# A change to a kernel

A Trainium2 kernel in raw Bass for eight cores. Each change is traced through the code before it is run; then its result is given, and at the end why.

## The inputs

From the reference program:

~~~python
kernel_name = 'mk_vit_tower_postln_d2_tok_img1024_r4_f86a9c'
~~~

The reference program's inputs, by name, type and shape, before any split over the cores:

~~~text
x: float32 [32, 3, 96, 96]
L0_tok_W: float32 [256, 768]
L0_tok_b: float32 [256]
L0_tok_cls_token: float32 [1, 1, 256]
L0_tok_pos_embedding: float32 [1, 37, 256]
L0_attn_q_heads: float32 [256, 256]
L0_attn_k_heads: float32 [256, 256]
L0_attn_v_heads: float32 [256, 256]
L0_attn_output_proj: float32 [256, 256]
L0_ffn_Wr: float32 [8, 256]
L0_ffn_We: float32 [8, 256, 256]
L1_attn_w_q: float32 [16, 64, 256]
L1_attn_w_k: float32 [16, 64, 256]
L1_attn_w_v: float32 [16, 64, 256]
L1_attn_w_o: float32 [1024, 256]
L1_ffn_w_gate: float32 [1024, 256]
L1_ffn_w_up: float32 [1024, 256]
L1_ffn_w_down: float32 [256, 1024]
~~~

## The kernel

This version passes the check below. Parts that the changes do not touch are left out, as marked.

~~~python
from contextlib import ExitStack
import numpy as np
import concourse.bass as bass
from concourse import mybir
F32 = mybir.dt.float32
F32R = mybir.dt.float32r
BF16 = mybir.dt.bfloat16
U32 = mybir.dt.uint32
ALU = mybir.AluOpType
ACT = mybir.ActivationFunctionType
AX = mybir.AxisListType
B, SIDE, PATCH, CH = 32, 96, 16, 3
CORES, PAIRS = 8, 2
PER_SIDE = SIDE // PATCH
S = PER_SIDE * PER_SIDE + 1
IMG = B // CORES // PAIRS
IMAGES = PAIRS * IMG
SLOT = 64
GT = SLOT * (IMG - 1) + S
T = IMAGES * S
TS = IMAGES * SLOT
D = 256
PD = CH * PATCH * PATCH
KP = PD // 128
KD = D // 128
# ... lines 26 to 30 left out
KO = W1 // 128
# ... lines 32 to 34 left out
KF = FF // 128
EPS = 1e-5
# ... lines 37 to 45 left out
ROWS = IMG * CAP
# ... lines 47 to 50 left out
ROUND = 1.5 * 2.0 ** 23
C_MASK, C_BEFORE = 128, 128 + S
# ... lines 53 to 56 left out
C_CLS = C_POS + KD * S
# ... lines 58 to 61 left out
FILLINGS = (
    ("tok", 0, 0), ("tok", 1, 1), ("k0", 0, 3), ("q0", 0, 2), ("s0", 0, 4, 5), ("s0", 1, 6, 7), ("v0", 0, 0),
    ("pt0", 0, 2, 3), ("pt0", 1, 4, 5), ("o0", 0, 7), ("o0", 1, 0), ("y0", 0, 1), ("t0", 0, 2), ("y0", 1, 6), ("t0", 1, 3),
    ("h1t", 0, 4), ("h1t", 1, 5), ("logit", 0, 7), ("logit", 1, 0), ("acc", 0, 2), ("acc", 1, 3), ("place", 0, 1),
    ("xs", 0, 4, 5), ("ye", 0, 6), ("ye", 1, 7), ("gt", 0, 0), ("gt", 1, 1), ("wsum", 0, 4),
# ... lines 67 to 76 stand in the diff
    ctx = ExitStack()
    with ctx:
        def sb(name, shape, dt=F32):
            return ctx.enter_context(nc.sbuf_tensor(name, shape, dt))
        def of_pairs(name, shape, dt=F32):
            return [sb(f"{name}_{g}", shape, dt) for g in range(PAIRS)]
        def sem(name):
            return ctx.enter_context(nc.semaphore(name))
        cst = sb("cst", [128, C_ALL])
        ident = cst[:, 0:128]
        mask_f = cst[0:GT, C_MASK:C_MASK + S]
# ... lines 88 to 91 left out
        pos_t = cst[:, C_POS:C_POS + KD * S].rearrange("p (k s) -> p k s", k=KD)
# ... lines 93 to 97 left out
        mask_b = sb("mask_b", [GT, S], BF16)
        ones = sb("ones", [128, 128])
        ones_b = sb("ones_b", [128, 128], BF16)
        few_ones = sb("few_ones", [128, 32], BF16)
        spare = sb("spare", [128, 1])
# ... lines 103 to 108 stand in the diff
        q1 = space_xw[:, 0:8 * T].rearrange("p (k t) -> p k t", k=8)
        k1 = space_xw[:, 8 * T:16 * T].rearrange("p (k t) -> p k t", k=8)
        space_w0 = sb("space_w0", [128, KD * 4 * D])
# ... lines 112 to 117 left out
        space_vo = sb("space_vo", [128, KD * W1 + KO * D])
        v1w_raw, o1w_raw = space_vo[:, 0:KD * W1], space_vo[:, KD * W1:KD * W1 + KO * D]
# ... lines 120 to 122 left out
        o1w_t = o1w_raw.rearrange("p (k n) -> p k n", k=KO)
# ... lines 124 to 130 left out
        wmean = sb("wmean", [128, 3])
        winv = sb("winv", [128, 3])
        gu_sq = sb("gu_sq", [128, 1])
        gu_size = sb("gu_size", [128, 1])
        h0t = sb("h0t", [128, KD, TS])
        q0, k0_of = sb("q0", [128, KD, T]), sb("k0_of", [128, 2, KD, T])
        v0 = sb("v0", [128, IMAGES, HP, 2 * (D0 + 1)])
        p = [sb(f"p_{b}", [GT, 16, SLOT]) for b in range(2)]
        pt = sb("pt", [GT, 16, 2 * SLOT])
# ... lines 140 to 142 left out
        rsum = of_pairs("rsum", [GT, H])
        o0 = of_pairs("o0", [GT, D])
        o0t = of_pairs("o0t", [128, KD, GT])
        h1 = of_pairs("h1", [GT, D])
        h1t = of_pairs("h1t", [128, KD, GT])
        slot_of = sb("slot_of", [GT, PAIRS, E, CAP])
        spread = sb("spread", [GT, PAIRS, E, PLACES])
        spread_t = of_pairs("spread_t", [128, 2, GT])
        xs = sb("xs", [128, PAIRS, KD, E, PLACES])
        ys = of_pairs("ys", [128, 2, D])
# ... lines 153 to 163 left out
        gates = sb("gates", [GT, PAIRS, E])
        h3 = of_pairs("h3", [GT, D])
        h2 = of_pairs("h2", [GT, D])
# ... lines 167 to 174 stand in the diff
        xscale = of_pairs("xscale", [GT, 1])
        xstep2 = of_pairs("xstep2", [GT, 1])
        hstep = of_pairs("hstep", [GT, 1])
        hstep127 = of_pairs("hstep127", [GT, 1])
        hleast = of_pairs("hleast", [GT, 1])
        xqt = of_pairs("xqt", [128, KD, GT], BF16)
        relu, hid, hidr, xr, z2 = [], [], [], [], []
        for space in (space_qk1, space_vo):
# ... lines 183 to 185 left out
            xr.append(space[0:GT, 3072:3328])
            z2.append(space[0:GT, 3328:3584])
        hmax = of_pairs("hmax", [GT, 1])
        hsize = of_pairs("hsize", [GT, 1])
        hscale = of_pairs("hscale", [GT, 1])
        ystep = of_pairs("ystep", [GT, 1])
        xgu = of_pairs("xgu", [GT, 1])
        yunit = of_pairs("yunit", [GT, 1])
        hqt = of_pairs("hqt", [128, KF, GT], BF16)
        res = of_pairs("res", [128, D])
        stats = of_pairs("stats", [GT, 4, 6])
        mv = of_pairs("mv", [GT, 4, 2])
        var_eps = of_pairs("var_eps", [GT, 4])
        rstd = of_pairs("rstd", [GT, 4])
# ... lines 200 to 206 stand in the diff
        v1w_hi_ready, v1w_lo_ready = sem("v1w_hi_ready"), sem("v1w_lo_ready")
        whole_h2t, h2t_ready = sem("whole_h2t"), sem("h2t_ready")
        o1t_ready = sem("o1t_ready")
        nmax_ready, p_exp = [sem("nmax0_ready"), sem("nmax1_ready")], [sem("p0_exp"), sem("p1_exp")]
        psums_ready, pshare_ready, p_shared = sem("psums_ready"), sem("pshare_ready"), sem("p_shared")
        pt_even, pt_odd = [sem("pt0_even"), sem("pt1_even")], [sem("pt0_odd"), sem("pt1_odd")]
        ys_ready = [sem("ys0_ready"), sem("ys1_ready")]
        spread_ready = sem("spread_ready")
        out_done = sem("out_done")
        pos_ready = sem("pos_ready")
        ones_ready, ones_b_ready = sem("ones_ready"), sem("ones_b_ready")
        tables_ready = sem("tables_ready")
        v0_ones = sem("v0_ones")
        wabs_ready, wmean_ready = sem("wabs_ready"), sem("wmean_ready")
# ... lines 221 to 230 stand in the diff
        esum_ready, share_ready = sem("esum_ready"), sem("share_ready")
        gate1_ready, gate2_ready = sem("gate1_ready"), sem("gate2_ready")
        cmax_ready, cmax127_ready, xstep_ready, xscale_ready = sem("cmax_ready"), sem("cmax127_ready"), sem("xstep_ready"), sem("xscale_ready")
        hstep127_ready, hleast_ready = sem("hstep127_ready"), sem("hleast_ready")
        xstep2_ready, hstep_ready = sem("xstep2_ready"), sem("hstep_ready")
        xr_ready = sem("xr_ready")
# ... lines 237 to 242 stand in the diff
        def half_banks(kind, n):
            b = BANKS_OF[kind, n][0]
            return psum[0:GT, b:b + 2, 0:4 * PAIRS * S].rearrange("p j (x s) -> p j x s", s=S)
        def score_rows(b):
            return p[b][:, :, 0:S].rearrange("p (z x) s -> p z x s", z=2)
        def drained_when(kind, n):
            if kind == "k0":
                return drained[kind], 2
            if kind in ("v0", "xs"):
# ... lines 252 to 257 stand in the diff
                return h2_ready, n + 1
            if kind == "gu":
                return (relu_ready, hid_ready)[n % 2], n // 2 + 1
            if kind == "wsum":
                return wmean_ready, n + 1
            if kind == "ot1":
                return o1t_ready, 2 * n + 2
            return drained[kind], n + 1
        claimed = []
        holders = {i: [] for i in range(8)}
        def claim(pe, kind, n=0):
            want = FILLINGS[len(claimed)]
            assert want[0:2] == (kind, n), f"{kind} {n} out of order"
            claimed.append((kind, n))
            for held in dict.fromkeys(h for i in want[2:] for h in holders[i]):
                if held[0] in ("pt0", "pt1"):
                    pe.wait_ge(pt_even[int(held[0][2])], held[1] + 1)
                    pe.wait_ge(pt_odd[int(held[0][2])], held[1] + 1)
                else:
                    pe.wait_ge(*drained_when(*held))
            for i in want[2:]:
                holders[i] = [(kind, n)]
            return bank_of(kind, n)
        def image(g, a):
            n = IMG * g + a
            return slice(n * S, n * S + S)
        def side(a, n=S):
            return slice(SLOT * a, SLOT * a + n)
        def packed(x):
            return x.rearrange("p (i s) -> p i s", s=SLOT)[:, :, 0:S]
        def tokens(g):
            return slice(g * IMG * SLOT, g * IMG * SLOT + GT)
        def rows(ps, n, width=GT):
            return ps[:, 0:n * width].rearrange("p (k t) -> p k t", k=n)
# ... lines 292 to 305 left out
        def _(sp):
# ... lines 307 to 310 left out
            for i, kind in ((1, "k0"), (0, "q0")):
                c = slice(i * D, (i + 1) * D)
                sp.dma_start(qk0w_t[:, :, c], qk0w[:, :, c]).then_inc(w_in[kind], 16)
# ... lines 314 to 323 left out
            sp.dma_start(ff_raw[2][:, :], wd).then_inc(w_in["down"], 16)
# ... lines 325 to 330 left out
        def _(pe):
            def mm(o, l, r, first=True, last=True):
                return nc.tensor.matmul(o, l, r, start=first, stop=last)
# ... lines 334 to 359 left out
            def project0(kind, at):
                ps = claim(pe, kind)
                pe.wait_ge(w_in[kind], 16)
# ... lines 363 to 368 left out
                last.then_inc(full[kind], 1)
# ... lines 370 to 381 left out
            def masks(layer, b):
                kind = f"s{layer}"
# ... lines 384 to 406 left out
            def p_flip(layer, b):
                kind = f"pt{layer}"
# ... lines 409 to 417 left out
                last.then_inc(full[kind], 1)
# ... lines 419 to 443 left out
            def out0(g):
# ... lines 445 to 448 left out
                last.then_inc(full["y0"], 1)
# ... lines 450 to 465 left out
            def places():
# ... lines 467 to 469 left out
                mm(ps[0:GT, 0:PAIRS * E], before_b[:, :], chosen[:, :, :].rearrange("p g e -> p (g e)")).then_inc(full["place"], 1)
# ... lines 471 to 479 left out
            def spread_flip(g):
                ps = claim(pe, "gt", g)
                pe.wait_ge(spread_ready, IMG)
                flip(ps, spread[:, g, :, :].rearrange("p e x -> p (e x)"), 2).then_inc(full["gt"], 1)
            def experts(g):
# ... lines 485 to 495 left out
                last.then_inc(full["ye"], 1)
            def combine(g):
# ... lines 498 to 501 left out
                last.then_inc(full["acc"], 1)
            def h2_flip(g):
# ... lines 504 to 506 left out
                pe.wait_ge(h2_ready, g + 1)
                flip(ps, h2[g], KD).then_inc(full["h2t"], 1)
# ... lines 509 to 518 left out
            def project1(f):
                ps = claim(pe, "qk1", f)
                pe.wait_ge(w_in["qk1a" if f < 4 else "qk1b"], 16)
                if f == 0:
                    pe.wait_ge(whole_h2t, PAIRS)
                for m in range(2):
                    for k in range(KD):
                        c = (2 * f + m) * 128
                        last = mm(ps[:, m * T:(m + 1) * T].rearrange("p (i s) -> p i s", s=S), qk1w_t[:, k, c:c + 128],
                                  packed(h2t[:, k, :]), k == 0, k == KD - 1)
                last.then_inc(full["qk1"], 1)
            def mix1(b):
                claim(pe, "ot1", b)
                pe.wait_ge(pt_even[1], b + 1)
                pe.wait_ge(pt_odd[1], b + 1)
                for g in range(PAIRS):
                    pe.wait_ge(drained["v1"], 2 * g + b + 1)
                    for i in range(4):
                        for z in range(2):
                            for a in range(IMG):
                                k, y = 2 * z + i // 2, i % 2
                                c = (PAIRS * k + g) * S
                                h = 8 * b + i + 4 * z
# ... lines 542 to 560 stand in the diff
                    keep_warm(WARM_NORM, ps)
                pe.wait_ge(xr_ready, g + 1)
                flip(ps, xr[g], KD).then_inc(full["xqt"], 1)
            def gate_up(g, u):
                ps = claim(pe, "gu", 4 * g + u)
# ... lines 566 to 569 left out
                for k in range(KD):
                    last = mm(ps[0:GT, :], xqt[g][:, k, :], w[:, k, (u // 2) * 512:(u // 2) * 512 + 512], k == 0, k == KD - 1)
                last.then_inc(full["gu"], 1)
            def hidr_flip(g, u):
                ps = claim(pe, "hqt", 2 * g + u)
# ... lines 575 to 578 left out
                flip(ps, hidr[g][:, 512 * u:512 * u + 512], 4).then_inc(full["hqt"], 1)
            def down(g):
                ps = claim(pe, "down", g)
# ... lines 582 to 588 stand in the diff
                ps = claim(pe, "wsum", i)
                pe.wait_ge(ones_ready, 1)
                pe.wait_ge(wabs_ready, 2 * i + 2)
                for half in range(2):
                    last = mm(ps[:, 0:1], ones[:, :], wabs[:, 2 * i + half:2 * i + half + 1], half == 0, half == 1)
                last.then_inc(full["wsum"], 1)
            pe.wait_ge(ones_b_ready, 2)
            warm_up()
            embed()
# ... lines 598 to 604 stand in the diff
            scores0(1)
            values0()
            p_flip(0, 0)
# ... lines 608 to 645 left out
            scores1(1)
            p_flip(1, 0)
            values1(1, 0)
# ... lines 649 to 664 stand in the diff
            xr_flip(1)
            keep_warm(2, banks[6])
            for u in GU_ORDER[1]:
                gate_up(1, u)
            keep_warm(8, banks[6])
            hidr_flip(0, 0)
# ... lines 671 to 679 stand in the diff
            def copy(o, i, scale=1.0):
                return nc.scalar.activation(o, i, ACT.Copy, scale=scale)
            def keep_q0():
                act.wait_ge(full["q0"], 1)
                copy(q0[:, :, :], rows(bank_of("q0"), KD, T), D0 ** -0.5).then_inc(drained["q0"], 1)
            def keep_v0(t):
                act.wait_ge(full["v0"], 1)
                act.wait_ge(v0_ones, 1)
                r = side(t, SLOT)
                copy(v0[r, :, :, t * (D0 + 1):t * (D0 + 1) + D0],
                     bank_of("v0")[r, :].rearrange("p (i h d) -> p i h d", i=IMAGES, h=HP)).then_inc(drained["v0"], 1)
            def exponentials(layer, b):
                act.wait_ge(drained[f"s{layer}"], b + 1)
                nc.scalar.activation(p[b][:, :, 0:S], p[b][:, :, 0:S], ACT.Exp).then_inc(p_exp[layer], 1)
            def keep_pt(layer, b):
                act.wait_ge(full[f"pt{layer}"], b + 1)
                copy(pt_of(b, 0), pt_ps(layer, b, 0)).then_inc(pt_even[layer], 1)
            def keep_o0t(g):
                act.wait_ge(full["t0"], g + 1)
                copy(o0t[g][:, :, :], rows(bank_of("t0", g), KD)).then_inc(drained["t0"], 1)
            def keep_h1t(g):
                act.wait_ge(full["h1t"], g + 1)
                copy(h1t[g][:, :, :], rows(bank_of("h1t", g), KD)).then_inc(drained["h1t"], 1)
            def keep_xs():
                act.wait_ge(full["xs"], 1)
                act.wait_ge(rest_ready, 2)
                copy(xs_of(0), xs_ps(0)).then_inc(drained["xs"], 1)
            def keep_spread(g):
                act.wait_ge(full["gt"], g + 1)
                copy(spread_t[g][:, :, :], rows(bank_of("gt", g), 2)).then_inc(drained["gt"], 1)
            def keep_ys():
                act.wait_ge(full["ye"], 1)
                copy(ys[0][:, :, :], bank_of("ye", 0).rearrange("p (u d) -> p u d", u=2)).then_inc(ys_ready[0], 1)
            def keep_h2t(g):
                act.wait_ge(full["h2t"], g + 1)
                ps = rows(bank_of("h2t", g), KD)
                copy(h2t[:, :, tokens(g)], ps).then_inc(whole_h2t, 1)
                copy(h2t_hi[g][:, :, :], ps).then_inc(drained["h2t"], 1)
# ... lines 718 to 722 left out
            def keep_v1(g, u):
                act.wait_ge(full["v1"], 2 * g + u + 1)
                ps = bank_of("v1", 2 * g + u)
                copy(v1[g][:, 512 * u:512 * u + 512], ps[0:GT, :]).then_inc(drained["v1"], 1)
            def keep_o1t(b):
                act.wait_ge(full["ot1"], b + 1)
                act.wait_ge(rest_ready, 4)
                copy(o1t_of(b, 0), ot1_ps(b, 0)).then_inc(o1t_ready, 1)
            def v1w_high(j):
                act.wait_ge(w_in["v1"], 16)
                c = slice(1024 * j, 1024 * j + 1024)
                copy(v1w_part[0][:, c], v1w_raw[:, c]).then_inc(v1w_hi_ready, 1)
# ... lines 735 to 737 left out
            def size_sum(i, half):
                act.wait_ge(w_in[("gate", "up", "down")[i]], 16)
# ... lines 740 to 742 left out
            def ternary_round(i, half):
                act.wait_ge(winv_ready, i + 1)
                x = ff_raw[i][:, 1024 * half:1024 * half + 1024]
                nc.scalar.activation(x, x, ACT.Identity, scale=winv[:, i:i + 1], bias=magic_t[:, :]).then_inc(wround, 1)
            def relu_gate(g, half):
                act.wait_ge(full["gu"], 4 * g + GU_ORDER[g].index(2 * half) + 1)
                nc.scalar.activation(relu[g][:, half, :], bank_of("gu", 4 * g + 2 * half)[0:GT, :], ACT.Relu).then_inc(relu_ready, 1)
# ... lines 750 to 752 left out
            def round_h(g, half):
                act.wait_ge(hscale_ready, g + 1)
                act.wait_ge(hid_ready, 2 * g + half + 1)
# ... lines 756 to 764 stand in the diff
            exponentials(0, 1)
            keep_pt(0, 0)
            keep_pt(0, 1)
# ... lines 768 to 804 left out
            ternary_round(1, 1)
            keep_o1t(0)
            keep_pt(1, 1)
# ... lines 808 to 824 stand in the diff
                for k in range(KD):
                    dve.wait_ge(full["tok"], k + 1)
                    nc.vector.tensor_tensor(packed(h0t[:, k, :]), bank_of("tok", k)[:, 0:T].rearrange("p (i s) -> p i s", s=S),
                                            pos_t[:, k:k + 1, :].to_broadcast([128, IMAGES, S]), ALU.add).then_inc(drained["tok"], 1)
            def keep_k0_of(par):
                dve.wait_ge(full["k0"], 1)
                nc.vector.tensor_scalar(k0_of[:, par, :, :], rows(bank_of("k0"), KD, T), half_of[:, par:par + 1], None,
                                        ALU.mult).then_inc(drained["k0"], 1)
            def keep_v0(t):
                dve.wait_ge(full["v0"], 1)
                r = side(t, SLOT)
                nc.vector.tensor_copy(v0[r, :, :, t * (D0 + 1):t * (D0 + 1) + D0],
                                      bank_of("v0")[r, :].rearrange("p (i h d) -> p i h d", i=IMAGES, h=HP)).then_inc(drained["v0"], 1)
            def row_max(layer, b):
                dve.wait_ge(full[f"s{layer}"], b + 1)
                nc.vector.tensor_reduce(nmax[b][:, :, :], half_banks(f"s{layer}", b), AX.X, ALU.max, negate=True).then_inc(nmax_ready[layer], 1)
                dve.wait_ge(nmax_ready[layer], b + 1)
                nc.vector.tensor_tensor(score_rows(b), half_banks(f"s{layer}", b),
                                        nmax[b][:, :, :].unsqueeze(3).to_broadcast([GT, 2, 8, S]), ALU.add).then_inc(drained[f"s{layer}"], 1)
# ... lines 844 to 846 left out
            def share_rows(b):
                dve.wait_ge(p_exp[1], b + 1)
                nc.vector.tensor_reduce(psums[b][:, :], p[b][:, :, 0:S], AX.X, ALU.add).then_inc(psums_ready, 1)
# ... lines 850 to 852 left out
                nc.vector.tensor_tensor(p[b][:, :, 0:S], p[b][:, :, 0:S], pshare[b][:, :].unsqueeze(2).to_broadcast([GT, 16, S]),
                                        ALU.mult).then_inc(p_shared, 1)
            def normalise0(g):
                dve.wait_ge(full["o0"], g + 1)
                ps = bank_of("o0", g)[0:GT, 0:H * (D0 + 1)].rearrange("p (h d) -> p h d", h=H)
                nc.vector.reciprocal(rsum[g][:, :], ps[:, :, D0]).then_inc(rsum_ready, 1)
                dve.wait_ge(rsum_ready, g + 1)
# ... lines 860 to 877 stand in the diff
                variance(g, 0, bank_of("y0", g)[0:GT, 0:D])
            def norm0_back(g):
                standardise(g, 0, h1[g][:, :], bank_of("y0", g)[0:GT, 0:D]).then_inc(h1_ready, 1)
# ... lines 881 to 883 left out
            def h2t_low(g):
                dve.wait_ge(drained["h2t"], g + 1)
                nc.vector.tensor_tensor(h2t_lo[g][:, :, :], h2t[:, :, tokens(g)], h2t_hi[g][:, :, :].bitcast(F32),
                                        ALU.subtract).then_inc(h2t_ready, 1)
            def v1w_low(j):
                c = slice(1024 * j, 1024 * j + 1024)
                dve.wait_ge(v1w_hi_ready, j + 1)
                nc.vector.tensor_tensor(v1w_part[1][:, c], v1w_raw[:, c], v1w_part[0][:, c].bitcast(F32), ALU.subtract).then_inc(v1w_lo_ready, 1)
            def keep_ys():
                dve.wait_ge(full["ye"], 2)
                nc.vector.tensor_copy(ys[1][:, :, :], bank_of("ye", 1).rearrange("p (u d) -> p u d", u=2)).then_inc(ys_ready[1], 1)
            def keep_o1t(b):
                dve.wait_ge(full["ot1"], b + 1)
                nc.vector.tensor_copy(o1t_of(b, 1), ot1_ps(b, 1)).then_inc(o1t_ready, 1)
            def choose_top(g):
                dve.wait_ge(full["logit"], g + 1)
                dve.nop(nofuse=True)
                nc.vector.max(top[:, g, :], bank_of("logit", g)[0:GT, 0:E]).then_inc(top_ready, 1)
            def choose_places(g):
                dve.wait_ge(top_ready, g + 1)
                dve.nop(nofuse=True)
                nc.vector.max_index(top_at[:, g, :], top[:, g, :], bank_of("logit", g)[0:GT, 0:E]).then_inc(drained["logit"], 1)
            def choose_rows():
                nc.vector.tensor_tensor(gap[:, :], top[:, :, 1], top[:, :, 0], ALU.subtract).then_inc(gap_ready, 1)
# ... lines 908 to 913 left out
                nc.vector.tensor_tensor(chosen[:, :, :], onehot[:, :, 0, :], onehot[:, :, 1, :], ALU.add).then_inc(chosen_ready, 1)
            def gate_sums():
# ... lines 916 to 918 left out
                nc.vector.tensor_scalar(esum[:, :], egap[:, :], 1.0, None, ALU.add).then_inc(esum_ready, 1)
                nc.vector.tensor_tensor(gate1[:, :, :], onehot[:, :, 1, :], over_experts(egap), ALU.mult).then_inc(gate1_ready, 1)
# ... lines 921 to 923 left out
                nc.vector.tensor_tensor(gate2[:, :, :], gate1[:, :, :], onehot[:, :, 0, :], ALU.add).then_inc(gate1_ready, 1)
                dve.wait_ge(share_ready, 1)
                dve.wait_ge(gate1_ready, 2)
                nc.vector.tensor_tensor(gates[:, :, :], gate2[:, :, :], over_experts(share), ALU.mult).then_inc(gate2_ready, 1)
            def slots():
                dve.wait_ge(full["place"], 1)
                place = bank_of("place")[0:GT, 0:PAIRS * E].rearrange("p (g e) -> p g e", g=PAIRS)
                nc.vector.tensor_tensor(slot_of[:, :, :, :], place.unsqueeze(3).to_broadcast([GT, PAIRS, E, CAP]),
                                        place_of.unsqueeze(1).unsqueeze(1).to_broadcast([GT, PAIRS, E, CAP]), ALU.is_equal).then_inc(drained["place"], 1)
            def spread_gates():
                dve.wait_ge(gate2_ready, 1)
                dve.wait_ge(drained["place"], 1)
                dve.wait_ge(rest_ready, 1)
                for a in range(IMG):
                    nc.vector.tensor_tensor(spread[side(a), :, :, CAP * a:CAP * a + CAP], slot_of[side(a), :, :, :],
                                            gates[side(a), :, :].unsqueeze(3).to_broadcast([S, PAIRS, E, CAP]), ALU.mult).then_inc(spread_ready, 1)
            def norm1_front(g):
                dve.wait_ge(full["acc"], g + 1)
# ... lines 942 to 969 stand in the diff
            def hidden(g, half):
                dve.wait_ge(full["gu"], 4 * g + GU_ORDER[g].index(2 * half + 1) + 1)
                dve.wait_ge(relu2_ready, 2 * g + half + 1)
                nc.vector.tensor_tensor(hid[g][:, half, :], relu[g][:, half, :], bank_of("gu", 4 * g + 2 * half + 1)[0:GT, :], ALU.mult).then_inc(hid_ready, 1)
            def hidden_size(g):
                dve.wait_ge(hid_ready, 2 * g + 2)
                nc.vector.tensor_reduce(hmax[g][:, :], hid[g].rearrange("p u n -> p (u n)"), AX.X, ALU.max,
                                        apply_absolute_value=True).then_inc(hmax_ready, 1)
            def h_scale(g):
                dve.wait_ge(hmax_ready, g + 1)
                dve.wait_ge(hleast_ready, g + 1)
                nc.vector.tensor_scalar(hsize[g][:, :], hmax[g][:, :], 1.0 / 127.0, hleast[g][:, :], ALU.mult, ALU.max).then_inc(hsize_ready, 1)
                dve.wait_ge(hsize_ready, g + 1)
                nc.vector.reciprocal(hscale[g][:, :], hsize[g][:, :]).then_inc(hscale_ready, 1)
            def round_h(g, half):
                dve.wait_ge(hscale_ready, g + 1)
                c = slice(half * 512, half * 512 + 512)
                nc.vector.tensor_scalar(hidr[g][:, c], hid[g][:, half, :], hscale[g][:, :], ROUND, ALU.mult, ALU.add).then_inc(hidr_ready_v, 1)
# ... lines 988 to 1006 stand in the diff
            def ternary_mean(i):
                dve.wait_ge(full["wsum"], i + 1)
                nc.vector.tensor_scalar(wmean[:, i:i + 1], bank_of("wsum", i)[:, 0:1], 1.0 / (D * FF), EPS, ALU.mult, ALU.max).then_inc(wmean_ready, 1)
            def ternary_inverse(i):
                dve.wait_ge(wmean_ready, i + 1)
                nc.vector.reciprocal(winv[:, i:i + 1], wmean[:, i:i + 1]).then_inc(winv_ready, 1)
            def gu_sizes():
# ... lines 1014 to 1020 stand in the diff
                dve.wait_ge(wclip, i + 1)
                nc.vector.tensor_scalar(wq[:, i, :], wq[:, i, :], -1.0, None, ALU.max).then_inc(wq_ready, 1)
            nc.vector.memset(few_ones[:, :], 1.0).then_inc(ones_b_ready, 1)
            nc.vector.memset(ones_b[:, :], 1.0).then_inc(ones_b_ready, 1)
# ... lines 1025 to 1030 stand in the diff
                nc.vector.memset(v0[side(t), :, :, c:c + 1], 1.0).then_inc(v0_ones, 1)
            dve.wait_ge(w_in["const"], 16)
            for k in range(KD):
                nc.vector.tensor_scalar(pos_t[:, k, 1:S], pos_t[:, k, 1:S], tokb_t[:, k:k + 1], None, ALU.add).then_inc(pos_ready, 1)
                nc.vector.tensor_scalar(pos_t[:, k, 0:1], pos_t[:, k, 0:1], cls_t[:, k:k + 1], None, ALU.add).then_inc(pos_ready, 1)
            nc.vector.tensor_copy(ident_b[:, :], ident).then_inc(tables_ready, 1)
            nc.vector.tensor_copy(before_b[:, :], before_f).then_inc(tables_ready, 1)
            nc.vector.tensor_copy(mask_b[:, :], mask_f).then_inc(tables_ready, 1)
# ... lines 1039 to 1042 left out
            dve.wait_ge(rest_ready, 6)
# ... lines 1044 to 1084 left out
            keep_pt(1, 1)
            ternary_mean(2)
            ternary_inverse(2)
# ... lines 1088 to 1102 stand in the diff
            keep_xqt(1)
            hidden(0, 1)
            hidden_size(0)
            h_scale(0)
            hidden(1, 0)
            hidden(1, 1)
# ... lines 1109 to 1122 stand in the diff
                norm3_back(g)
# ... lines 1124 to 1132 stand in the diff
                pool.wait_ge(xstep_ready, g + 1)
                times(xstep2[g][:, :], xstep[g][:, :], xstep[g][:, :]).then_inc(xstep2_ready, 1)
                times(xgu[g][:, :], xstep[g][:, :], gu_size[0:GT, :]).then_inc(xgu_ready, 1)
# ... lines 1136 to 1139 left out
                nc.gpsimd.tensor_scalar(hstep127[g][:, :], hstep[g][:, :], 127.0 / EPS, None, ALU.mult).then_inc(hstep127_ready, 1)
                times(yunit[g][:, :], hstep[g][:, :], wmean[0:GT, 2:3]).then_inc(yunit_ready, 1)
                pool.wait_ge(hstep127_ready, g + 1)
                nc.gpsimd.tensor_tensor(hleast[g][:, :], hstep127[g][:, :], mone[0:GT, :], ALU.pow).then_inc(hleast_ready, 1)
            def y_step(g):
                pool.wait_ge(hsize_ready, g + 1)
                pool.wait_ge(yunit_ready, g + 1)
                nc.gpsimd.tensor_tensor(ystep[g][:, :], hsize[g][:, :], yunit[g][:, :], ALU.mult).then_inc(ystep_ready, 1)
            nc.gpsimd.memset(ones[:, :], 1.0).then_inc(ones_ready, 1)
            nc.gpsimd.memset(h0t[:, :, :].rearrange("p k (i s) -> p (k i) s", s=SLOT)[:, :, S:SLOT], 0.0).then_inc(gaps_ready, 1)
            nc.gpsimd.memset(v0[:, :, :, :], 0.0).then_inc(v0_ones, 1)
            nc.gpsimd.memset(pt[:, :, GT:], 1.0).then_inc(gaps_ready, 1)
            nc.gpsimd.memset(spread[:, :, :, :], 0.0).then_inc(rest_ready, 1)
            nc.gpsimd.memset(xs[:, :, :, :, ROWS:], 0.0).then_inc(rest_ready, 1)
# ... lines 1154 to 1159 stand in the diff
            deviation(0, 0)
            deviation(1, 0)
            for g in range(PAIRS):
                deviation(g, 1)
# ... lines 1164 to 1171 stand in the diff
            deviation(0, 3)
            deviation(1, 3)
_ORDER = ["consts", "xw", "qk0w", "v0w", "o0w", "we", "qk1w", "v1w", "o1w", "wg", "wu", "wd"]
def kernel(**inputs):
# ... lines 1176 to 1178 left out
    def rows(w, k):
        return np.ascontiguousarray(w.reshape(k, 128, -1).transpose(1, 0, 2))
    patches = a["x"].reshape(B, CH, PER_SIDE, PATCH, PER_SIDE, PATCH).transpose(0, 2, 4, 1, 3, 5).reshape(B, S - 1, PD)
    xs = np.zeros((B, S, PD), patches.dtype)
    xs[:, 1:] = patches
    xp = xs.reshape(CORES, T, KP, 128).transpose(0, 3, 2, 1)
    tokw = rows(a["L0_tok_W"].T, KP)
    t = np.arange(GT)
    used = t % SLOT < S
    same = (t[:, None] // SLOT == t[None, :] // SLOT) & used[:, None] & used[None, :]
    s = np.arange(S)
    consts = np.zeros((128, C_ALL), np.float32)
    consts[:, 0:128] = np.eye(128)
    consts[:GT, C_MASK:C_MASK + S] = np.where(used[:, None] & (s[None, :] > t[:, None] % SLOT), MASKED, 0.0)
# ... lines 1193 to 1198 left out
    consts[:, C_POS:C_POS + KD * S] = a["L0_tok_pos_embedding"].reshape(S, KD, 128).transpose(2, 1, 0).reshape(128, -1)
# ... lines 1200 to 1236 left out
~~~

## The check

Each version is built for the chip and then run in the instruction-level simulator with its race detector on. The run must end, and the outputs must be finite and agree with the reference within bounds. A version can fail by a data race, a semaphore race, a deadlock, NaN or inf, wrong values, a read of memory that it has not written, or a refusal by the build. The simulator fills memory that was never written with NaN and refuses most reads of bytes that still belong to an earlier tile. The race detector takes semaphore waits and drains, with what follows from them, as order. Queue order serves between TensorE's matmuls and transposes, except in the row-tile case below; on another engine it does not order a compute instruction's write after an earlier compute instruction's read, whatever the distance. It also counts as data races, when nothing orders them, two engines on one PSUM bank and 32-partition quadrant, reads included; two matmuls from different row tiles of one tiling mode into one bank and quadrant; and two Pool instructions in which different Q7 cores both read or both write the same 16 partitions, the cores being counted from each operand's start partition. A wait on an engine's compute instruction covers its earlier compute instructions. Most reads of SBUF or PSUM bytes last written under another tensor's name are refused, padding included.

## Change 1, to the kernel above

~~~diff
--- before.py
+++ after.py
@@ -67,10 +67,10 @@
     ("h2t", 0, 6), ("v1", 0, 7), ("h2t", 1, 5), ("v1", 1, 0),
     ("qk1", 0, 4), ("qk1", 1, 1), ("qk1", 2, 2), ("qk1", 3, 3), ("s1", 0, 6, 7), ("wsum", 1, 0), ("qk1", 4, 5), ("qk1", 5, 4),
     ("qk1", 6, 0), ("qk1", 7, 1), ("s1", 1, 2, 3), ("pt1", 0, 6, 7), ("v1", 2, 4), ("v1", 3, 5), ("ot1", 0, 0, 1),
-    ("pt1", 1, 2, 3), ("y1", 0, 6), ("y1", 1, 7), ("wsum", 2, 4), ("ot1", 1, 4, 5),
+    ("pt1", 1, 2, 3), ("wsum", 2, 4), ("y1t", 0, 6), ("y1t", 1, 7), ("ot1", 1, 4, 5), ("y1", 0, 6), ("y1", 1, 7),
     ("xqt", 0, 0), ("gu", 0, 1), ("gu", 1, 2), ("gu", 2, 3), ("gu", 3, 4), ("xqt", 1, 5),
-    ("gu", 4, 0), ("gu", 6, 7), ("gu", 5, 1), ("gu", 7, 2), ("hqt", 0, 3), ("hqt", 1, 4), ("hqt", 2, 5), ("hqt", 3, 0),
-    ("down", 0, 1), ("down", 1, 7))
+    ("gu", 4, 0), ("gu", 6, 7), ("gu", 5, 1), ("gu", 7, 2), ("hqt", 0, 3), ("hqt", 1, 4), ("down", 0, 1), ("hqt", 2, 5), ("hqt", 3, 0),
+    ("down", 1, 7))
 BANKS_OF = {f[0:2]: f[2:] for f in FILLINGS}
 KINDS = list(dict.fromkeys(f[0] for f in FILLINGS))
 def vit_tower(nc, consts, xw, qk0w, v0w, o0w, we, qk1w, v1w, o1w, wg, wu, wd, out):
@@ -103,6 +103,7 @@
         mhalf = sb("mhalf", [128, 1])
         mone = sb("mone", [128, 1])
         magic_t = sb("magic_t", [128, 1])
+        nmagic_t = sb("nmagic_t", [128, 1])
         space_xw = sb("space_xw", [128, KP * (T + D)])
         xw_t = space_xw[:, :].rearrange("p (k n) -> p k n", k=KP)
         x_in, tokw_t = xw_t[:, :, 0:T], xw_t[:, :, T:T + D]
@@ -167,8 +168,10 @@
         h2t = sb("h2t", [128, KD, TS])
         h2t_hi = of_pairs("h2t_hi", [128, KD, GT], F32R)
         h2t_lo = of_pairs("h2t_lo", [128, KD, GT], F32R)
+        y1t = sb("y1t", [128, KD, IMAGES * SLOT])
         o1t = sb("o1t", [128, KO, IMAGES * SLOT])
-        centred = of_pairs("centred", [GT, D])
+        lack = of_pairs("lack", [GT, D])
+        nh3 = of_pairs("nh3", [GT, D])
         cmax = of_pairs("cmax", [GT, 1])
         cmax127 = of_pairs("cmax127", [GT, 1])
         xstep = of_pairs("xstep", [GT, 1])
@@ -200,7 +203,7 @@
         psum = ctx.enter_context(nc.psum_tensor("psum", [128, 8, 512], F32))
         banks = [psum[:, i, :] for i in range(8)]
         full = {k: sem("full_" + k) for k in KINDS}
-        drained = {k: sem("drained_" + k) for k in KINDS if k not in ("y0", "gu", "wsum", "acc", "ot1", "pt0", "pt1", "ye")}
+        drained = {k: sem("drained_" + k) for k in KINDS if k not in ("y0", "gu", "wsum", "acc", "ot1", "pt0", "pt1", "ye", "hqt")}
         gaps_ready, rest_ready = sem("gaps_ready"), sem("rest_ready")
         w_in = {k: sem("in_" + k) for k in
                 ["xw0", "xw1", "xw2", "xw3", "const", "q0", "k0", "v0", "o0", "we0", "we1", "we2", "we3", "qk1a", "qk1b", "v1", "o1", "gate", "up", "down"]}
@@ -221,10 +224,10 @@
         winv_ready, gu_sq_ready, gu_size_ready = sem("winv_ready"), sem("gu_sq_ready"), sem("gu_size_ready")
         wround, wclip, wq_ready = sem("wround"), sem("wclip"), sem("wq_ready")
         rsum_ready = sem("rsum_ready")
-        ln_stats = [sem(f"ln_stats{i}") for i in range(4)]
-        ln_var = [sem(f"ln_var{i}") for i in range(4)]
-        ln_shift = [sem(f"ln_shift{i}") for i in range(4)]
-        ln_rstd = [sem(f"ln_rstd{i}") for i in range(4)]
+        ln_stats = sem("ln_stats")
+        ln_var = sem("ln_var")
+        ln_shift = sem("ln_shift")
+        ln_rstd = sem("ln_rstd")
         h1_ready, h2_ready, h3_ready, out_ready = sem("h1_ready"), sem("h2_ready"), sem("h3_ready"), sem("out_ready")
         top_ready, atf_ready = sem("top_ready"), sem("atf_ready")
         onehot_ready, chosen_ready, gap_ready, egap_ready = sem("onehot_ready"), sem("chosen_ready"), sem("gap_ready"), sem("egap_ready")
@@ -237,6 +240,8 @@
         relu_ready, relu2_ready, hid_ready = sem("relu_ready"), sem("relu2_ready"), sem("hid_ready")
         hmax_ready, hsize_ready, hscale_ready = sem("hmax_ready"), sem("hsize_ready"), sem("hscale_ready")
         xgu_ready, yunit_ready, ystep_ready = sem("xgu_ready"), sem("yunit_ready"), sem("ystep_ready")
+        nh3_ready = sem("nh3_ready")
+        hqt_ready = [sem("hqt0_ready"), sem("hqt1_ready")]
         hidr_ready, hidr_ready_v = sem("hidr_ready"), sem("hidr_ready_v")
         def bank_of(kind, n=0):
             return banks[BANKS_OF[kind, n][0]]
@@ -252,6 +257,8 @@
                 return drained[kind], 2
             if kind == "ye":
                 return ys_ready[n], 1
+            if kind == "hqt":
+                return hqt_ready[n // 2], n % 2 + 1
             if kind == "y0":
                 return h1_ready, n + 1
             if kind == "acc":
@@ -542,19 +549,22 @@
                                 last = mm(psum[64 * y:64 * y + 64, BANKS_OF["ot1", b][a], c:c + S], v1[g][side(a), D1 * h:D1 * h + D1],
                                           pt[side(a), 8 * b + PAIRS * k + g, side(y)])
                 last.then_inc(full["ot1"], 1)
-            def residual1(g):
-                ps = claim(pe, "y1", g)
-                pe.wait_ge(h2_ready, g + 1)
-                mm(ps[0:GT, 0:D], ident[0:GT, 0:GT], h2[g][:, :], True, False)
-            def out1(g, start, stop):
-                ps = bank_of("y1", g)
+            def out1(m, start, stop):
                 if start == 0:
+                    claim(pe, "y1t", m)
                     pe.wait_ge(w_in["o1"], 16)
                 pe.wait_ge(o1t_ready, 2 * (start // 4) + 2)
+                ps = bank_of("y1t", m)[:, 0:T].rearrange("p (i s) -> p i s", s=S)
                 for k in range(start, stop):
-                    last = mm(ps[0:GT, 0:D], o1t[:, k, IMG * SLOT * g:IMG * SLOT * g + GT], o1w_t[:, k, :], False, k == KO - 1)
+                    last = mm(ps, o1w_t[:, k, m * 128:(m + 1) * 128], packed(o1t[:, k, :]), k == 0, k == KO - 1)
                 if stop == KO:
-                    last.then_inc(full["y1"], 1)
+                    last.then_inc(full["y1t"], 1)
+            def y1_flip(g):
+                ps = claim(pe, "y1", g)
+                pe.wait_ge(drained["y1t"], KD)
+                for m in range(KD):
+                    last = nc.tensor.transpose(ps[0:GT, m * 128:(m + 1) * 128], y1t[:, m, tokens(g)], ident)
+                last.then_inc(full["y1"], 1)
             def xr_flip(g):
                 ps = claim(pe, "xqt", g)
                 if g == 0:
@@ -582,7 +592,7 @@
                 pe.wait_ge(wq_ready, 3)
                 for k in range(KF):
                     if k % 4 == 0:
-                        pe.wait_ge(drained["hqt"], 2 * g + k // 4 + 1)
+                        pe.wait_ge(hqt_ready[g], k // 4 + 1)
                     last = mm(ps[0:GT, 0:D], hqt[g][:, k, :], down_q[:, k, :], k == 0, k == KF - 1)
                 last.then_inc(full["down"], 1)
             def sum_sizes(i):
@@ -598,7 +608,7 @@
             keep_warm(WARM_Q, banks[7])
             project0("k0", D)
             project0("q0", 0)
-            pe.wait_ge(tables_ready, 6)
+            pe.wait_ge(tables_ready, 7)
             masks(0, 0)
             masks(0, 1)
             scores0(0)
@@ -649,16 +659,15 @@
             values1(1, 1)
             mix1(0)
             p_flip(1, 1)
-            residual1(0)
-            residual1(1)
             sum_sizes(2)
             out1(0, 0, 4)
             out1(1, 0, 4)
             mix1(1)
             out1(0, 4, KO)
             out1(1, 4, KO)
+            y1_flip(0)
+            y1_flip(1)
             xr_flip(0)
-            pe.wait_ge(drained["y1"], 1)
             for u in GU_ORDER[0]:
                 gate_up(0, u)
             keep_warm(2, banks[6])
@@ -671,9 +680,9 @@
             keep_warm(2, banks[6])
             hidr_flip(0, 1)
             keep_warm(2, banks[6])
+            down(0)
             hidr_flip(1, 0)
             hidr_flip(1, 1)
-            down(0)
             down(1)
         @block.scalar
         def _(act):
@@ -756,9 +765,24 @@
                 c = slice(half * 512, half * 512 + 512)
                 nc.scalar.activation(hidr[g][:, c], hid[g][:, half, :], ACT.Identity, scale=hscale[g][:, :],
                                      bias=magic_t[0:GT, :]).then_inc(hidr_ready, 1)
+            def lack_of(g):
+                act.wait_ge(ln_var, 4 + g + 1)
+                nc.scalar.activation(lack[g][:, :], bank_of("y1", g)[0:GT, 0:D], ACT.Identity, scale=-1.0,
+                                     bias=mv[g][:, 2, 0:1]).then_inc(drained["y1"], 1)
+            def scale_lack(g):
+                act.wait_ge(drained["y1"], g + 1)
+                act.wait_ge(ln_rstd, 4 + g + 1)
+                copy(nh3[g][:, :], lack[g][:, :], rstd[g][:, 2:3]).then_inc(nh3_ready, 1)
+            def keep_h3(g):
+                act.wait_ge(nh3_ready, g + 1)
+                copy(h3[g][:, :], nh3[g][:, :], -1.0).then_inc(h3_ready, 1)
+            def keep_hqt(g, u):
+                act.wait_ge(full["hqt"], 2 * g + u + 1)
+                nc.scalar.activation(hqt[g][:, 4 * u:4 * u + 4, :], rows(bank_of("hqt", 2 * g + u), 4), ACT.Identity,
+                                     bias=nmagic_t[:, :]).then_inc(hqt_ready[g], 1)
             act.wait_ge(ones_ready, 1)
             nc.scalar.activation(spare[:, :], ones[:, 0:1], ACT.Exp)
-            act.wait_ge(tables_ready, 6)
+            act.wait_ge(tables_ready, 7)
             keep_q0()
             exponentials(0, 0)
             keep_v0(0)
@@ -808,17 +832,26 @@
             ternary_round(2, 0)
             ternary_round(2, 1)
             keep_o1t(1)
+            lack_of(0)
+            scale_lack(0)
+            lack_of(1)
+            scale_lack(1)
             relu_gate(0, 0)
             square_gate(0, 0)
             relu_gate(0, 1)
             square_gate(0, 1)
+            keep_h3(0)
             relu_gate(1, 0)
             relu_gate(1, 1)
             square_gate(1, 0)
             square_gate(1, 1)
             round_h(0, 0)
             round_h(0, 1)
+            keep_hqt(0, 0)
+            keep_hqt(0, 1)
             round_h(1, 1)
+            keep_h3(1)
+            keep_hqt(1, 0)
         @block.vector
         def _(dve):
             def keep_h0t():
@@ -860,18 +893,18 @@
                 nc.vector.tensor_tensor(o0[g][:, :].rearrange("p (h d) -> p h d", h=H), ps[:, :, 0:D0],
                                         rsum[g][:, :].unsqueeze(2).to_broadcast([GT, H, D0]), ALU.mult).then_inc(drained["o0"], 1)
             def variance(g, i, src):
-                nc.vector.bn_stats(stats[g][:, i, :], src).then_inc(ln_stats[i], 1)
-                dve.wait_ge(ln_stats[i], g + 1)
+                nc.vector.bn_stats(stats[g][:, i, :], src).then_inc(ln_stats, 1)
+                dve.wait_ge(ln_stats, 2 * i + g + 1)
                 dve.nop(nofuse=True)
-                nc.vector.bn_aggr(mv[g][:, i, :], stats[g][:, i, :]).then_inc(ln_var[i], 1)
+                nc.vector.bn_aggr(mv[g][:, i, :], stats[g][:, i, :]).then_inc(ln_var, 1)
                 shifted(g, i)
             def shifted(g, i):
-                dve.wait_ge(ln_var[i], g + 1)
+                dve.wait_ge(ln_var, 2 * i + g + 1)
                 dve.nop(nofuse=True)
-                nc.vector.tensor_scalar(var_eps[g][:, i:i + 1], mv[g][:, i, 1:2], EPS, None, ALU.add).then_inc(ln_shift[i], 1)
+                nc.vector.tensor_scalar(var_eps[g][:, i:i + 1], mv[g][:, i, 1:2], EPS, None, ALU.add).then_inc(ln_shift, 1)
             def standardise(g, i, dst, src):
-                dve.wait_ge(ln_var[i], g + 1)
-                dve.wait_ge(ln_rstd[i], g + 1)
+                dve.wait_ge(ln_var, 2 * i + g + 1)
+                dve.wait_ge(ln_rstd, 2 * i + g + 1)
                 return nc.vector.tensor_scalar(dst, src, mv[g][:, i, 0:1], rstd[g][:, i:i + 1], ALU.subtract, ALU.mult)
             def norm0_front(g):
                 dve.wait_ge(full["y0"], g + 1)
@@ -942,28 +975,35 @@
                 variance(g, 1, bank_of("acc", g)[0:GT, 0:D])
             def norm1_back(g):
                 standardise(g, 1, h2[g][:, :], bank_of("acc", g)[0:GT, 0:D]).then_inc(h2_ready, 1)
+            def keep_y1t(m):
+                dve.wait_ge(full["y1t"], m + 1)
+                dve.wait_ge(whole_h2t, PAIRS)
+                dve.wait_ge(rest_ready, 7)
+                nc.vector.tensor_tensor(packed(y1t[:, m, :]), bank_of("y1t", m)[:, 0:T].rearrange("p (i s) -> p i s", s=S),
+                                        packed(h2t[:, m, :]), ALU.add).then_inc(drained["y1t"], 1)
             def norm2_stats(g):
                 dve.wait_ge(full["y1"], g + 1)
-                variance(g, 2, bank_of("y1", g)[0:GT, 0:D])
-            def norm2_centre(g):
-                dve.wait_ge(ln_var[2], g + 1)
-                nc.vector.tensor_scalar(centred[g][:, :], bank_of("y1", g)[0:GT, 0:D], mv[g][:, 2, 0:1], None, ALU.subtract).then_inc(drained["y1"], 1)
+                nc.vector.bn_stats(stats[g][:, 2, :], bank_of("y1", g)[0:GT, 0:D]).then_inc(ln_stats, 1)
+            def norm2_var(g):
+                dve.wait_ge(ln_stats, 4 + g + 1)
+                dve.nop(nofuse=True)
+                nc.vector.bn_aggr(mv[g][:, 2, :], stats[g][:, 2, :]).then_inc(ln_var, 1)
+                shifted(g, 2)
             def norm2_size(g):
                 dve.wait_ge(drained["y1"], g + 1)
-                nc.vector.tensor_reduce(cmax[g][:, :], centred[g][:, :], AX.X, ALU.max, apply_absolute_value=True).then_inc(cmax_ready, 1)
+                nc.vector.tensor_reduce(cmax[g][:, :], lack[g][:, :], AX.X, ALU.max, apply_absolute_value=True).then_inc(cmax_ready, 1)
                 dve.wait_ge(cmax_ready, g + 1)
-                nc.vector.tensor_scalar(cmax127[g][:, :], cmax[g][:, :], 1.0 / 127.0, None, ALU.mult).then_inc(cmax127_ready, 1)
+                nc.vector.tensor_scalar(cmax127[g][:, :], cmax[g][:, :], -1.0 / 127.0, None, ALU.mult).then_inc(cmax127_ready, 1)
             def norm2_back(g):
-                dve.wait_ge(ln_rstd[2], g + 1)
+                dve.wait_ge(ln_rstd, 4 + g + 1)
                 dve.wait_ge(cmax127_ready, g + 1)
-                nc.vector.tensor_scalar(xstep[g][:, :], cmax127[g][:, :], rstd[g][:, 2:3], EPS / 127.0, ALU.mult, ALU.max).then_inc(xstep_ready, 1)
-                nc.vector.tensor_scalar(h3[g][:, :], centred[g][:, :], rstd[g][:, 2:3], None, ALU.mult).then_inc(h3_ready, 1)
+                nc.vector.tensor_scalar(xstep[g][:, :], cmax127[g][:, :], rstd[g][:, 2:3], -EPS / 127.0, ALU.mult, ALU.min).then_inc(xstep_ready, 1)
                 dve.wait_ge(xstep_ready, g + 1)
                 nc.vector.reciprocal(xscale[g][:, :], xstep[g][:, :]).then_inc(xscale_ready, 1)
             def round_x(g):
                 dve.wait_ge(xscale_ready, g + 1)
-                dve.wait_ge(h3_ready, g + 1)
-                nc.vector.tensor_scalar(xr[g], h3[g][:, :], xscale[g][:, :], ROUND, ALU.mult, ALU.add).then_inc(xr_ready, 1)
+                dve.wait_ge(nh3_ready, g + 1)
+                nc.vector.tensor_scalar(xr[g], nh3[g][:, :], xscale[g][:, :], ROUND, ALU.mult, ALU.add).then_inc(xr_ready, 1)
             def keep_xqt(g):
                 dve.wait_ge(full["xqt"], g + 1)
                 nc.vector.tensor_scalar(xqt[g][:, :, :], rows(bank_of("xqt", g), KD), ROUND, 127.0, ALU.subtract, ALU.min).then_inc(drained["xqt"], 1)
@@ -988,19 +1028,20 @@
             def keep_hqt(g, u):
                 dve.wait_ge(full["hqt"], 2 * g + u + 1)
                 nc.vector.tensor_scalar(hqt[g][:, 4 * u:4 * u + 4, :], rows(bank_of("hqt", 2 * g + u), 4), ROUND, 127.0,
-                                        ALU.subtract, ALU.min).then_inc(drained["hqt"], 1)
+                                        ALU.subtract, ALU.min).then_inc(hqt_ready[g], 1)
             def norm3_sum(g):
                 dve.wait_ge(full["down"], g + 1)
                 dve.wait_ge(ystep_ready, g + 1)
+                dve.wait_ge(h3_ready, g + 1)
                 nc.vector.scalar_tensor_tensor(z2[g], bank_of("down", g)[0:GT, 0:D], ystep[g][:, :], h3[g][:, :],
                                                ALU.mult, ALU.add).then_inc(drained["down"], 1)
             def norm3_stats(g):
                 dve.wait_ge(drained["down"], g + 1)
-                nc.vector.bn_stats(stats[g][:, 3, :], z2[g]).then_inc(ln_stats[3], 1)
+                nc.vector.bn_stats(stats[g][:, 3, :], z2[g]).then_inc(ln_stats, 1)
             def norm3_var(g):
-                dve.wait_ge(ln_stats[3], g + 1)
+                dve.wait_ge(ln_stats, 6 + g + 1)
                 dve.nop(nofuse=True)
-                nc.vector.bn_aggr(mv[g][:, 3, :], stats[g][:, 3, :]).then_inc(ln_var[3], 1)
+                nc.vector.bn_aggr(mv[g][:, 3, :], stats[g][:, 3, :]).then_inc(ln_var, 1)
                 shifted(g, 3)
             def norm3_back(g):
                 standardise(g, 3, res[g][0:GT, :], z2[g]).then_inc(out_ready, 1)
@@ -1014,7 +1055,7 @@
                 dve.wait_ge(wmean_ready, 2)
                 nc.vector.tensor_tensor(gu_sq[:, :], wmean[:, 0:1], wmean[:, 0:1], ALU.mult).then_inc(gu_sq_ready, 1)
                 dve.wait_ge(gu_sq_ready, 1)
-                nc.vector.tensor_tensor(gu_size[:, :], gu_sq[:, :], wmean[:, 1:2], ALU.mult).then_inc(gu_size_ready, 1)
+                nc.vector.tensor_scalar(gu_size[:, :], gu_sq[:, :], wmean[:, 1:2], -1.0, ALU.mult, ALU.mult).then_inc(gu_size_ready, 1)
             def ternary_keep(i):
                 dve.wait_ge(wround, 2 * i + 2)
                 nc.vector.tensor_scalar(wq[:, i, :], ff_raw[i][:, :], ROUND, 1.0, ALU.subtract, ALU.min).then_inc(wclip, 1)
@@ -1025,6 +1066,7 @@
             nc.vector.memset(magic_t[:, :], ROUND).then_inc(tables_ready, 1)
             nc.vector.memset(mhalf[:, :], -0.5).then_inc(tables_ready, 1)
             nc.vector.memset(mone[:, :], -1.0).then_inc(tables_ready, 1)
+            nc.vector.memset(nmagic_t[:, :], -ROUND).then_inc(tables_ready, 1)
             dve.wait_ge(v0_ones, 1)
             for t in range(KD):
                 c = t * (D0 + 1) + D0
@@ -1088,15 +1130,17 @@
             ternary_keep(1)
             keep_o1t(1)
             ternary_keep(2)
+            keep_y1t(0)
+            keep_y1t(1)
             norm2_stats(0)
-            norm2_centre(0)
+            norm2_var(0)
+            norm2_stats(1)
             norm2_size(0)
+            norm2_var(1)
             norm2_back(0)
             round_x(0)
-            norm2_stats(1)
+            norm2_size(1)
             keep_xqt(0)
-            norm2_centre(1)
-            norm2_size(1)
             norm2_back(1)
             round_x(1)
             hidden(0, 0)
@@ -1109,14 +1153,11 @@
             hidden_size(1)
             h_scale(1)
             round_h(1, 0)
-            keep_hqt(0, 0)
-            keep_hqt(0, 1)
-            keep_hqt(1, 0)
+            norm3_sum(0)
             keep_hqt(1, 1)
-            norm3_sum(0)
             norm3_stats(0)
+            norm3_var(0)
             norm3_sum(1)
-            norm3_var(0)
             norm3_stats(1)
             norm3_var(1)
             for g in range(PAIRS):
@@ -1124,9 +1165,9 @@
         @block.gpsimd
         def _(pool):
             def deviation(g, i):
-                pool.wait_ge(ln_shift[i], g + 1)
+                pool.wait_ge(ln_shift, 2 * i + g + 1)
                 pool.nop(nofuse=True)
-                nc.gpsimd.tensor_tensor(rstd[g][:, i:i + 1], var_eps[g][:, i:i + 1], mhalf[0:GT, :], ALU.pow).then_inc(ln_rstd[i], 1)
+                nc.gpsimd.tensor_tensor(rstd[g][:, i:i + 1], var_eps[g][:, i:i + 1], mhalf[0:GT, :], ALU.pow).then_inc(ln_rstd, 1)
             def h_steps(g):
                 def times(o, i, j):
                     return nc.gpsimd.tensor_tensor(o, i, j, ALU.mult)
@@ -1154,6 +1195,7 @@
             for b in range(2):
                 nc.gpsimd.memset(p[b][:, :, S:], 0.0).then_inc(rest_ready, 1)
             nc.gpsimd.memset(o1t[:, :, :].rearrange("p k (i s) -> p (k i) s", s=SLOT)[:, :, S:], 0.0).then_inc(rest_ready, 1)
+            nc.gpsimd.memset(y1t[:, :, :].rearrange("p k (i s) -> p (k i) s", s=SLOT)[:, :, S:], 0.0).then_inc(rest_ready, 1)
             for g in range(PAIRS):
                 nc.gpsimd.memset(res[g][:, :], 0.0).then_inc(rest_ready, 1)
             pool.wait_ge(tables_ready, 3)
@@ -1164,8 +1206,8 @@
             pool.wait_ge(gu_size_ready, 1)
             pool.wait_ge(wmean_ready, 3)
             deviation(0, 2)
+            deviation(1, 2)
             h_steps(0)
-            deviation(1, 2)
             h_steps(1)
             y_step(0)
             y_step(1)
~~~

### Trace

1. Hunks in order.
- FILLINGS: "wsum" 2 moves up, "y1t" 0/1 take banks 6/7, "y1" 0/1 reuse 6/7, and "down" 0 moves before "hqt" 2.
- New buffers: nmagic_t [128,1], y1t [128,2,256], lack and nh3 (replacing centred).
- Semaphores: "hqt" leaves `drained`, the four-element ln_* lists become single semaphores, and nh3_ready and hqt_ready[0..1] are new.
- `drained_when` gets an "hqt" case.
- PE: residual1 goes, out1 produces a transposed result, y1_flip is new, down waits on hqt_ready[g], tables_ready goes to 7, `pe.wait_ge(drained["y1"], 1)` goes, and down(0) runs earlier.
- ACT: lack_of, scale_lack, keep_h3 and keep_hqt are new.
- DVE: ln counts become 2i+g+1, keep_y1t is new, norm2 is split, signs are flipped, gu_size is negated, nmagic_t is set, and the tail is reordered.
- Pool: y1t gaps get a memset, and deviation(1,2) moves before h_steps(0).

2. Claim order. PE claims: ot1 0, pt1 1, wsum 2 (sum_sizes), y1t 0, y1t 1, ot1 1, y1 0, y1 1, xqt 0, gu 0-3, xqt 1, gu 4,6,5,7, hqt 0, hqt 1, down 0, hqt 2, hqt 3, down 1. This equals the new FILLINGS, so the assert holds. y1t 0 in bank 6 waits pt_even[1] and pt_odd[1] >= 1. ot1 1 on 4,5 waits wmean_ready 3 and drained v1 4. The DVE runs ternary_mean(2) before its keep_o1t(1), so there is no cycle.

3. Shapes. S=37, GT=101, T=148, TS=256. out1 writes 148 fp32 columns in bank 6 or 7. Those groups stay open across mix1(1), which writes only banks 4,5, so their written bits survive. y1_flip transposes [128,101] blocks into [101,128], at columns 0 and 128.

4. y1t gap columns 37..63 of each slot are read by y1_flip. Who writes them? The Pool memset does. rest_ready counts are: spread 1, xs 2, p 3 and 4, o1t 5, y1t 6, res 7 and 8. keep_y1t has `dve.wait_ge(rest_ready, 7)`, which covers 6, and y1_flip waits `drained["y1t"], KD`. h2t is covered by whole_h2t 2. The DVE wait of 6 no longer reaches the first res memset, but norm3_back waits ln_rstd, produced by later Pool instructions, and that covers it. The gaps close.

5. tables_ready. magic 1, mhalf 2, mone 3, nmagic 4, ident, before, mask 7. Pool's wait of 3 still covers mhalf and mone. ACT and PE wait for 7.

6. Merged ln semaphores. For i=2, ln_stats goes 5 (g=0) then 6 (g=1). norm2_var waits 5 and 6, and ln_var and ln_shift follow. Pool makes ln_rstd 5, 6 and then 7, 8 in deviation order. For i=3, norm3_stats(0) gives 7, var(0) waits 7, stats(1) gives 8. One engine makes each semaphore, in the printed order. The DVE calls for i=0,1 are in left-out lines; nothing printed contradicts their order.

7. Bank 6 and 7 readers. bn_stats on bank 6 finishes before ln_var 5, and `act.wait_ge(ln_var, 4 + g + 1)` precedes ACT's read, so ACT and DVE do not meet on bank 6. The same holds with 6 for bank 7. The removed drained y1 wait guarded keep_warm(…, banks[6]). xr_flip(0) waits xr_ready 1, whose round_x waited nh3_ready 1, which followed drained y1 1 on ACT. The order therefore still exists. gu 6 on bank 7 claims with drained y1 2.

8. Signs. lack = mean - y, nh3 = -h3, xstep = min(-cmax·rstd/127, -EPS/127), negative. xr = nh3/xstep + ROUND has the sign of h3. xstep2 is positive and xgu = xstep·gu_size is negative times negative. hstep's own line is left out; with xstep2·xgu it is positive. Gap rows are 0: rstd is finite from EPS, xscale is about -1.3e7, and the product is 0. hleast, about an inverse cube of 8e-8 with its factors, stays within fp32. The ACT keep_hqt drops the min with 127. |hid|·hscale is at most about 127, so rounding stays there.

9. Operands. gu_size uses a pointer scalar and an immediate on VectorE, all in SBUF. The ACT bias and scale operands are [GT,1] or [128,1]; the Trainium skill's ScalarE page gives scale and bias as immediates or per-partition pointers. ACT may read PSUM.

10. Deadlock in the first part. ACT's lack_of(0) needs ln_var 5 and scale_lack(0) needs deviation(0,2). lack_of(1) needs norm2_var(1), which sits behind norm2_size(0), which needs drained y1 1. scale_lack(1) needs deviation(1,2), now before h_steps(0). There is no cycle.

11. Tail for g=0. ACT runs keep_hqt(0,0) then keep_hqt(0,1), so hqt_ready[0] is 1 then 2 from one engine, u=0 first. down(0) waits 1 before k=0..3 and 2 before k=4..7. That is sound. norm3_sum(0) waits full down 1, ystep_ready 1 and h3_ready 1. None depends on later DVE work.

12. Tail for g=1. Who increments hqt_ready[1]? ACT's last line `keep_hqt(1, 0)` does, and DVE's `keep_hqt(1, 1)` after norm3_sum(0) does too. Both do `.then_inc(hqt_ready[g], 1)`. PE's down(1) does `pe.wait_ge(hqt_ready[g], k // 4 + 1)`: at k=0 it waits for 1, then reads hqt[1][:, 0..3, :], the half that ACT writes.

13. Is the DVE increment ordered after the ACT one? ACT waits full hqt >= 3, after round_h(1,1) and keep_h3(1). DVE waits full hqt >= 4, from hidr_flip(1,1). That flip depends on rounded data, possibly on ACT's round_h(1,1), but on nothing from ACT's keep_hqt(1,0). hqt 3's claim of bank 0 waits relu_ready 3, not hqt_ready. norm3_sum(0) needs h3_ready 1, an earlier ACT instruction. No edge joins the two increments.

14. Does another PE wait cover ACT's copy? down(1)'s claim of bank 7 waits relu_ready 4, made earlier on ACT, and `wq_ready, 3` is from DVE. Neither comes after keep_hqt(1,0). Value 1 can therefore be met by ACT or by DVE. If DVE's arrives first, k=0..3 read a half not yet written. The wait for 2 at k=4 comes too late for those reads. In contrast, o1t_ready is also shared, but PE waits 2 and 4 for it, and mix1(1) follows the wait for 2, so each pair is complete.

15. Weighing. The deciding fault is structural: a wait of 1 on a semaphore that two unordered engines raise. It exists on every schedule as a semaphore ambiguity. The data race on hqt[1] half 0 is its consequence, reached at the matmul after the wait. Elsewhere the banks, gaps, signs and waits close. The forecast is a semaphore race on hqt_ready[1], with a data race on the same bytes as the second candidate.

Verdict before the run: it fails with a semaphore race (chance of passing: 4 in 100).

### Result

The version failed with a semaphore race.

~~~text
SemaphoreRace: PE (I-933) waits for semaphore $243 hqt1_ready >= 1, which can be met by Activation (I-1095) (incremented it to 1) and also by DVE (I-1380) (incremented it to 2): on hardware the wait may pass after either.
~~~

## Trying a fix

Steps 12 to 14 found this fault: semaphore $243 hqt1_ready gets one count from Activation (I-1095, keep_hqt(1, 0)) and one from DVE (I-1380, keep_hqt(1, 1)), unordered, so the wait for 1 in down(1), PE I-933, proves neither half. A repair must count both before k = 0. The unused drained_when entry for "hqt" 2 has the same slip.

~~~diff
--- before.py
+++ after.py
@@ -259,5 +259,5 @@
                 return ys_ready[n], 1
             if kind == "hqt":
-                return hqt_ready[n // 2], n % 2 + 1
+                return hqt_ready[n // 2], max(n // 2, n % 2) + 1
             if kind == "y0":
                 return h1_ready, n + 1
@@ -593,5 +593,5 @@
                 for k in range(KF):
                     if k % 4 == 0:
-                        pe.wait_ge(hqt_ready[g], k // 4 + 1)
+                        pe.wait_ge(hqt_ready[g], max(g, k // 4) + 1)
                     last = mm(ps[0:GT, 0:D], hqt[g][:, k, :], down_q[:, k, :], k == 0, k == KF - 1)
                 last.then_inc(full["down"], 1)
~~~

For g = 1 both waits now ask for 2, the total of the two copies, so either order of the increments is complete before the first matmul. For g = 0 the waits stay 1 and 2, both from ACT. No new cycle arises: neither copy depends on down(1), and norm3_sum(0) needs only down(0). No semaphore is added. The remaining risk is a fault that the first one hid, in left-out lines or in the values with changed signs. Chance of passing: 90 in 100.

The patched version passed the check.

The pass confirms that a wait for both counts removes the ambiguity, and shows no second fault; the patched version was not run on a chip. The patch cures the fault but adds more order than needed: the k = 0 to 3 matmuls of `down(1)` now also wait for DVE's copy. So "A repair must count both before k = 0" is too strict: with one semaphore for ACT's half and another for DVE's, each half could be waited for just before its own matmuls. The `drained_when` edit guards no printed claim and is not proven alone. The forecast's "norm3_sum(0) needs only down(0)" is false: it also waits for `ystep_ready` and `h3_ready`.

## Why change 1 failed

The rule is the settled one for a wait for at least a count: an increment that the wait did not count, but that could meet it in place of a counted one, is safe only when it is ordered after the wait or after the increments that the wait counted. DVE's was ordered after neither.

Before the change every `keep_hqt` ran on DVE and raised `drained["hqt"]` in program order, so `2 * g + k // 4 + 1` named one definite copy.

A chip could be harmed (not run): the Trainium skill's overview says engines run in parallel and synchronize only through semaphores. If DVE's increment landed first, the k = 0 to 3 matmuls could read a half that ACT had not finished.

The trace in hindsight. The forecast of a semaphore race was right, and steps 12 to 14 decided it. The data race named as second candidate was not what the run reported.

Step 4 is false where it says that the gap columns "of each slot" are read by `y1_flip`. `tokens(g)` takes 101 columns, which are the whole first slot of a pair and the 37 used columns of its second, so only the first slot's gap is read. The Pool memset covers it.

Step 7 says that the removed wait "guarded keep_warm(…, banks[6])". The diff shows `pe.wait_ge(drained["y1"], 1)` directly before `gate_up(0, u)`, with calls on `banks[6]` after it, so that purpose is an inference. The order that the step derives through `xr_ready` stands.

Step 8's sign for hstep and its range for hleast rested on left-out lines, and step 6 leaned on unseen calls for i=0 and 1. The patched version keeps these parts and passed in the simulator, which bears them out only as far as the check reaches and says nothing about the chip.

To carry over. When a copy moves to another engine, list which engine raises each count of its semaphore; if two unordered engines share it, a wait that can be met by one engine's increment and also by the other's is ambiguous, so give each engine its own semaphore, or wait for the full total and accept the added order.
